# A change to a kernel

A Trainium2 kernel in raw Bass. Each change is traced through the code before it is run; then its result is given, and at the end why.

## The inputs

From the reference program:

~~~python
kernel_name = 'mk_conv_seq_d1_conv_nhwc96_fe286c'
_drawn_inputs = setup_inputs
def setup_inputs(seed: int = 0):
    np.random.seed(seed)
    _w = jnp.asarray
    def _rec_inputs():
        import jax
        import jax.numpy as jnp
        _gk = jax.random.key(seed)
        x = -9.26e-05 + 0.9999 * jax.random.normal(jax.random.fold_in(_gk, 1), (8, 512, 96, 96), jnp.float32)
        return x
    x = _rec_inputs()
    def _L0_conv_setup():
        import jax, jax.numpy as jnp
        import numpy as np
        B, C, H, W = (8, 512, 96, 96)
        CQ = C // 8
        NEG = jnp.float32(1e+30)
        ks = jax.random.split(jax.random.key(seed), 8)
        s = 0.05
        return {'x': jax.random.normal(ks[0], (B, C, H, W), jnp.float32), 'Wq': jax.random.normal(ks[1], (CQ, C), jnp.float32) * s, 'bq': jnp.zeros((CQ,), jnp.float32), 'Wk': jax.random.normal(ks[2], (CQ, C), jnp.float32) * s, 'bk': jnp.zeros((CQ,), jnp.float32), 'Wv': jax.random.normal(ks[3], (C, C), jnp.float32) * s, 'bv': jnp.zeros((C,), jnp.float32), 'gamma': jnp.full((1,), 0.1, jnp.float32)}
    _L0_conv_all = _L0_conv_setup()
    _L0_conv_in = {k: v for k, v in _L0_conv_all.items() if k in ('Wq', 'bq', 'Wk', 'bk', 'Wv', 'bv', 'gamma', )}
    del _L0_conv_all
    return {
        "x": x,
        "L0_conv_Wq": _L0_conv_in["Wq"],
        "L0_conv_bq": _L0_conv_in["bq"],
        "L0_conv_Wk": _L0_conv_in["Wk"],
        "L0_conv_bk": _L0_conv_in["bk"],
        "L0_conv_Wv": _L0_conv_in["Wv"],
        "L0_conv_bv": _L0_conv_in["bv"],
        "L0_conv_gamma": _L0_conv_in["gamma"],
    }
def setup_inputs(seed=0):
    import zlib
    import numpy as np
    out = dict(_drawn_inputs(seed))
    spreads = {'L0_conv_bq': (0.0, 0.321), 'L0_conv_bk': (0.0, 0.8), 'L0_conv_bv': (0.0, 0.8)}
    factors = {}
    for name, (base, spread) in spreads.items():
        noise = np.random.default_rng([zlib.crc32(name.encode()), seed]).standard_normal(out[name].shape)
        drawn = base * np.exp(spread * noise) if base else spread * noise
        out[name] = jnp.asarray(drawn.astype(out[name].dtype))
    for name, factor in factors.items():
        out[name] = (out[name] * factor).astype(out[name].dtype)
    return out
~~~

## The kernel

This version passes the check below. Parts that the changes do not touch are left out, as marked.

~~~python
from contextlib import ExitStack
import concourse.bass as bass
from concourse import mybir
ALU = mybir.AluOpType
ACT = mybir.ActivationFunctionType
AX_X = mybir.AxisListType.X
AX_XY = mybir.AxisListType.XY
F32 = mybir.dt.float32
F32R = mybir.dt.float32r
P = 128
N = 96
POS = N * N
ROWS = 4
CP = ROWS * N
CHUNKS = N // ROWS
ERING = 4
# ... lines 17 to 19 left out
PIECES = N // PIECE
PROLOGUE_PIECES = 3
# ... lines 22 to 28 stand in the diff
A_FIRST, A_LAST = 6, 17
B_FIRST, B_LAST = 18, 22
B_EACH = 5
def a_chunks(n):
    return [2 * (n - A_FIRST), 2 * (n - A_FIRST) + 1] if A_FIRST <= n <= A_LAST else []
# ... lines 34 to 38 left out
def criss_cross_attention(nc, x, x_col, x_row, wqk_t, wv_t, bqk, bv, gamma, out):
    B = x.shape[0]
    C = wv_t.shape[0]
    CT = C // P
    CQ = wqk_t.shape[1] // 2
    assert x.shape[1] == CHUNKS and x.shape[2] == P and x.shape[3] == CT * CP and 2 * CQ == P
    HALVES = 2
    halves = [slice(h * CT // HALVES, (h + 1) * CT // HALVES) for h in range(HALVES)]
# ... lines 47 to 49 left out
    with ctx:
        def sb(name, shape, dt=F32, at=None):
            return (at or ctx).enter_context(nc.sbuf_tensor(name, shape, dt))
        def sem(name):
            return ctx.enter_context(nc.semaphore(name))
        with ExitStack() as s1:
            XA = sb("XA", [P, 2, CT, CP], F32, s1)
            Sx = sb("Sx", [P, 2, CT, CP], F32R, s1)
            E = sb("E", [P, ERING, CP], F32, s1)
            KQ = sb("KQ", [P, POS], F32, s1)
# ... lines 60 to 68 left out
        Y = sb("Y", [P, CHUNKS + 1, CT, CP])
        SX_SLOTS, E_SLOT, KQ_SLOT, KG_SLOT = (2, 3), 4, 5, 11
        Wv_hi = sb("Wv_hi", [P, CT, C], F32R)
        Wv_lo = sb("Wv_lo", [P, CT, C], F32R)
        Wqk_hi = sb("Wqk_hi", [P, CT, P], F32R)
        Wqk_lo = sb("Wqk_lo", [P, CT, P], F32R)
        XT = sb("XT", [P, XRING, PIECE, C])
        with ExitStack() as s3:
            raw_v = sb("raw_v", [P, CT, C], F32, s3)
# ... lines 78 to 84 stand in the diff
        F = sb("F", [P, 2, BLOCKS, N])
        ident = sb("ident", [N, N])
        bqk_sb = sb("bqk_sb", [P, 1])
# ... lines 88 to 94 stand in the diff
            return XA_first[:, m % 4 - 2, :, :] if a == 0 and m % 4 >= 2 else XA[:, m % 2, :, :]
        def sx(a, m):
            return Sx_first if a == 0 and m % 2 else Sx
        def split_halves(a):
            return halves if a else [halves[0], slice(CT // HALVES, CT - 1)]
        def qk_ps(a, m):
            return bank[3] if a == 0 and m % 2 else bank[5]
        def er_ps(a, m):
            return bank[4] if a == 0 and m % 2 else bank[6]
        def turns(a):
            return 2 if a == 0 else 1
# ... lines 106 to 116 left out
        def no_keys(i):
            return slice(N, P) if p_buffer(i) % 2 else slice(0, BLOCK)
        def by_row(at):
            return at.rearrange("p (b r f) -> p r b f", b=BLOCKS, r=ROWS)
        def by_block(at):
            return at.rearrange("p (b r f) -> p b r f", b=BLOCKS, r=ROWS)
        def per_block(at):
            return at.rearrange("k (p q) -> k q p", q=BLOCKS).unsqueeze(2).to_broadcast((N, BLOCKS, COPIES, BLOCK))
# ... lines 125 to 143 stand in the diff
        c_moved_dve, c_moved_act, r_added = sem("c_moved_dve"), sem("c_moved_act"), sem("r_added")
        y_hi_made, y_lo_made, y_half_used = sem("y_hi_made"), sem("y_lo_made"), sem("y_half_used")
        proj_summed, out_made = sem("proj_summed"), sem("out_made")
        xres_in = [sem(f"xres_in{j}") for j in range(2)]
# ... lines 148 to 156 stand in the diff
        def e_no(a, i):
# ... lines 158 to 163 stand in the diff
            return i % PRING if i >= CHUNKS else i % PRING_C
        def p_loads(b, i):
# ... lines 166 to 173 left out
        def out_landed(eng, b, n):
            if n == CHUNKS - 1:
                eng.wait_ge(last_stored, past(last_stored, 16 * CT * (b + 1)))
            else:
                each = (CHUNKS - n % 2) // 2
                eng.wait_ge(out_stored[n % 2], past(out_stored[n % 2], 16 * (b * each + n // 2 + 1)))
        def e_landed(eng, a, i):
            eng.wait_ge(e_stored[i % ERING], past(e_stored[i % ERING], 16 * (a * (2 * CHUNKS // ERING) + i // ERING + 1)))
# ... lines 182 to 188 left out
        def _(sp):
            for s in by_dma:
                sp.sem_inc(s, START[s])
            def load_xa(a, m):
                if m >= 2:
                    sp.wait_ge(x_lo_made, past(x_lo_made, (a * CHUNKS + m - 1) * HALVES))
# ... lines 195 to 197 left out
            def load_xa_first(m):
                if m >= 4:
                    sp.wait_ge(x_lo_made, past(x_lo_made, (m - 3) * HALVES))
                    sp.wait_ge(qk_summed, past(qk_summed, m - 3))
                sp.dma_start(xa(0, m).rearrange("p t n -> p (t n)"), x[0, m, :, :]).then_inc(xa_first_in[m % 4], 16)
            def store_row_energies(a, m):
                sp.wait_ge(e_exped, past(e_exped, e_no(a, m)))
                sp.dma_start(e_dram[1, a, m, :, :, :].rearrange("b i x -> i b x"),
                             E[0:N, m % ERING, :].rearrange("p (b x) -> p b x", b=BLOCKS))\
                    .then_inc(e_stored[m % ERING], 16)
# ... lines 208 to 237 left out
            def store_out(b, n):
                sp.wait_ge(out_made, past(out_made, (b * CHUNKS + n + 1) * CT))
                sp.dma_start(out[b, n, :, :], Y[:, out_slot(n), :, :].rearrange("p t n -> p (t n)"))\
                    .then_inc(out_stored[n % 2], 16)
            def store_last(b, c):
                n = CHUNKS - 1
                sp.wait_ge(out_made, past(out_made, (b * CHUNKS + n) * CT + c + 1))
                sp.dma_start(out[b, n, :, c * CP:(c + 1) * CP], Y[:, out_slot(n), c, :]).then_inc(last_stored, 16)
# ... lines 246 to 261 left out
            def row_stage(b, more):
                load_xres(b, 0)
                load_p(b, CHUNKS + 4)
                for n in range(CHUNKS):
                    a_now = a_chunks(n) if more else []
                    b_now = b_groups(n) if more else []
                    if n + 1 < CHUNKS:
                        load_xres(b, n + 1)
                    elif more:
                        load_p(b + 1, PRING)
# ... lines 272 to 279 stand in the diff
                        load_xt(b, 1, 2 * n + 6)
                    if n + 5 < CHUNKS:
                        load_p(b, CHUNKS + n + 5)
# ... lines 283 to 289 stand in the diff
                        store_row_energies(b + 1, CHUNKS - 1)
                    for g in b_now[:3]:
# ... lines 292 to 294 left out
                    else:
                        for c in range(CT - 1 if more else CT):
# ... lines 297 to 301 left out
            def prologue():
                sp.dma_start(raw_qk[:, :, :], wqk_t.rearrange("(t p) n -> p t n", p=P)).then_inc(wqk_in, 16)
                load_xa_first(0)
                sp.dma_start(bqk_sb[:, :], bqk).then_inc(small_in, 16)
# ... lines 306 to 309 left out
                for m in range(CHUNKS):
                    if m + 4 == CHUNKS:
                        sp.dma_start(raw_v[:, :, :], wv_t.rearrange("(t p) n -> p t n", p=P)).then_inc(wv_in, 16)
                        sp.wait_ge(zeros_made, 3)
# ... lines 314 to 328 left out
            def last(b):
# ... lines 330 to 335 left out
        def _(pool):
            for s in by_pool:
                pool.sem_inc(s, START[s])
            def gather_k(a, g):
                if g == 0:
                    pool.wait_ge(kq_evicted, past(kq_evicted, (a + 1) * CHUNKS))
                    pool.wait_ge(kg_zeroed, a + 1)
                pool.wait_ge(e_summed, past(e_summed, e_no(a, CHUNKS + g - 2)))
                src = KQ[0:CQ, :].rearrange("p (h w) -> p w h", w=N)[:, g * ROWS:(g + 1) * ROWS, :]
                nc.gpsimd.tensor_copy(Kg[0:CQ, g % 2, :].rearrange("p (w h) -> p w h", w=ROWS), src)\
                    .then_inc(k_gathered, 1)
            def zero_kg(a, before=True):
                if before:
                    out_landed(pool, a - 1, KG_SLOT)
                    pool.wait_ge(p_scaled, past(p_scaled, p_no(a - 1, CHUNKS + B_FIRST + 3)))
                nc.gpsimd.memset(Kg[CQ:P, :, :], 0.0).then_inc(kg_zeroed, 1)
                pool.wait_ge(kg_zeroed, a + 1)
            def mask(a, g):
                pool.wait_ge(e_exped, past(e_exped, e_no(a, CHUNKS + g)))
                at = by_block(E[0:N, g % ERING, :])
                nc.gpsimd.affine_select(out=at, in_=at, compare_op=ALU.not_equal, fill=0.0, base=0,
                                        pattern=[[-BLOCK, BLOCKS], [0, ROWS], [-1, BLOCK]], channel_multiplier=1)\
                    .then_inc(c_masked, 1)
            def scale(b, i):
                along, n = i // CHUNKS, i % CHUNKS
                if n == 0:
                    pool.wait_ge(f_made, past(f_made, b * 2 + along + 1))
                pool.wait_ge(p_in[p_buffer(i)], past(p_in[p_buffer(i)], 16 * p_loads(b, i)))
                f = F[:, along, :, n * ROWS:(n + 1) * ROWS].unsqueeze(3).to_broadcast((P, BLOCKS, ROWS, BLOCK))
                at = by_block(weights(i))
                nc.gpsimd.tensor_tensor(at, at, f, ALU.mult).then_inc(p_scaled, 1)
            def column_stage(b):
                for i in range(PRING):
# ... lines 369 to 385 stand in the diff
                        gather_k(b + 1, 1)
                    for g in b_now[:3]:
                        if g + 2 < CHUNKS:
                            gather_k(b + 1, g + 2)
# ... lines 390 to 395 stand in the diff
                        mask(b + 1, g)
            def prologue():
                nc.gpsimd.memset(ident[:, :], 0.0).then_inc(ident_made, 1)
                pool.wait_ge(ident_made, 1)
                nc.gpsimd.affine_select(out=ident[:, :], in_=ident[:, :], compare_op=ALU.not_equal, fill=1.0,
                                        base=0, pattern=[[-1, N]], channel_multiplier=1).then_inc(ident_made, 1)
# ... lines 402 to 407 stand in the diff
                pool.wait_ge(zeros_made, 3)
                zero_kg(0, before=False)
# ... lines 410 to 418 left out
            def last(b):
# ... lines 420 to 423 left out
        def _(act):
            for s in by_act:
                act.sem_inc(s, START[s])
            def round_x(a, m):
# ... lines 428 to 434 left out
                for h, cts in enumerate(split_halves(a)):
                    if h == 0:
                        act.wait_ge(x_half_used, past(x_half_used, a * CHUNKS + m + 1 - turns(a)))
                    else:
                        act.wait_ge(qk_summed, past(qk_summed, a * CHUNKS + m + 1 - turns(a)))
                    nc.scalar.activation(sx(a, m)[:, 0, cts, :], xa(a, m)[:, cts, :], ACT.Copy).then_inc(x_hi_made, 1)
            def evict_kq(a, m, before=True):
                ps = qk_ps(a, m)
                act.wait_ge(qk_summed, past(qk_summed, a * CHUNKS + m + 1))
                act.wait_ge(e_summed, past(e_summed, e_no(a, m - 2)))
                if m % 4 == 0 and before:
                    out_landed(act, a - 1, KQ_SLOT + m // 4)
# ... lines 447 to 452 stand in the diff
            def exponentials(a, i):
                act.wait_ge(e_shifted, past(e_shifted, shift_no(a, i)))
                at = E[0:N, i % ERING, :]
# ... lines 456 to 469 stand in the diff
                    act.wait_ge(kq_evicted, past(kq_evicted, (a + 1) * CHUNKS))
                act.wait_ge(e_summed, past(e_summed, e_no(a, CHUNKS + g - 2)))
                src = KQ[CQ:P, :].rearrange("p (h w) -> p w h", w=N)[:, g * ROWS:(g + 1) * ROWS, :]
                nc.scalar.activation(Q[0:CQ, g % 2, :].rearrange("p (w h) -> p w h", w=ROWS), src, ACT.Copy)\
                    .then_inc(q_gathered, 1)
            def move_column(b, i):
                act.wait_ge(o_summed, past(o_summed, o_no(b, i)))
# ... lines 477 to 487 stand in the diff
                        act.wait_ge(proj_summed, past(proj_summed, (b * CHUNKS + n) * CT))
                    nc.scalar.activation(Sy[:, 0, cts, :], Y[:, n + 1, cts, :], ACT.Copy).then_inc(y_hi_made, 1)
            def choose_factors(a):
                act.wait_ge(e_summed, past(e_summed, e_no(a, 2 * CHUNKS - 1)))
                nc.scalar.activation(Kg[0:N, 0, :].rearrange("k (q b p) -> k q b p", q=BLOCKS, b=COPIES),
                                     per_block(ident[:, :]), ACT.Copy).then_inc(f_chooser, 1)
            def factors(a):
                act.wait_ge(st_step, a * 7 + 3)
                nc.scalar.activation(st[0:N, 1:3, :], st[0:N, 1:3, :], ACT.Exp).then_inc(st_exped, 1)
            def column_stage(b):
                for j in range(2):
                    out_landed(act, b - 1, CHUNKS - 3 + j)
                act.wait_ge(y_lo_made, past(y_lo_made, b * CHUNKS * HALVES))
                for i in range(ERING):
                    e_landed(act, b, 2 * CHUNKS - ERING + i)
                act.wait_ge(f_made, past(f_made, b * 2 + 2))
                for g in range(CHUNKS):
                    move_column(b, g * ROWS + 1)
                    move_column(b, g * ROWS + 3)
                    if b == 0 and g in V_HI_GROUPS:
                        round_v(V_HI_GROUPS.index(g))
            def row_stage(b, more):
                round_y(b, 0)
                for n in range(CHUNKS):
# ... lines 512 to 535 stand in the diff
                            gather_q(b + 1, g + 2)
                        exponentials(b + 1, CHUNKS + g)
                if more:
                    choose_factors(b + 1)
                    factors(b + 1)
            def prologue():
                act.wait_ge(wqk_in, 16)
                nc.scalar.activation(Wqk_hi[:, :, :], raw_qk[:, :, :], ACT.Copy).then_inc(w_hi_made, 1)
                round_x(0, 0)
                round_x(0, 1)
                act.wait_ge(small_in, 48)
                for m in range(CHUNKS):
                    evict_kq(0, m, before=False)
                    if m + 2 < CHUNKS:
                        round_x(0, m + 2)
                    if m:
# ... lines 552 to 565 left out
            def last(b):
# ... lines 567 to 570 left out
        def _(dve):
            for s in by_dve:
                dve.sem_inc(s, START[s])
            def low_x(a, m):
                for h, cts in enumerate(split_halves(a)):
                    dve.wait_ge(x_hi_made, past(x_hi_made, (a * CHUNKS + m) * HALVES + h + 1))
                    nc.vector.tensor_tensor(sx(a, m)[:, 1, cts, :], xa(a, m)[:, cts, :],
                                            sx(a, m)[:, 0, cts, :].bitcast(F32), ALU.subtract).then_inc(x_lo_made, 1)
            def low_y(b, n, h):
                dve.wait_ge(y_hi_made, past(y_hi_made, (b * CHUNKS + n) * HALVES + h + 1))
                nc.vector.tensor_tensor(Sy[:, 1, halves[h], :], Y[:, n + 1, halves[h], :],
                                        Sy[:, 0, halves[h], :].bitcast(F32), ALU.subtract).then_inc(y_lo_made, 1)
# ... lines 583 to 586 left out
            def shift(a, i, before=True):
                along, n = 1 - i // CHUNKS, i % CHUNKS
                src = er_ps(a, n) if along else ec_ps[n % 2]
                ps = src[0:N, 0:CP].rearrange("p (r n) -> p r n", r=ROWS)
                m = mx(along)[:, n * ROWS:(n + 1) * ROWS]
                dve.wait_ge(e_summed, past(e_summed, e_no(a, i)))
                if i == CHUNKS and before:
                    out_landed(dve, a - 1, KG_SLOT)
                nc.vector.tensor_reduce(m, ps, AX_X, ALU.max, negate=True).then_inc(e_maxed, 1)
                if i == 0 and before:
                    out_landed(dve, a - 1, E_SLOT)
                e_landed(dve, a, i - ERING)
                dve.wait_ge(e_maxed, past(e_maxed, e_no(a, i)))
# ... lines 600 to 610 stand in the diff
                    dve.wait_ge(e_exped, past(e_exped, e_no(a, i)))
                else:
                    dve.wait_ge(c_masked, past(c_masked, a * CHUNKS + n + 1))
                nc.vector.tensor_reduce(zs(along)[:, n * ROWS:(n + 1) * ROWS], by_row(E[0:N, i % ERING, :]), AX_XY, ALU.add)\
                    .then_inc(z_summed, 1)
            def factors(a, before=True):
                dve.wait_ge(st_turned, a + 1)
                dve.wait_ge(e_maxed, past(e_maxed, e_no(a, 2 * CHUNKS - 1)))
# ... lines 619 to 622 left out
                nc.vector.tensor_tensor(st[0:N, 1, :], st[0:N, 0, :], mx(0), ALU.subtract).then_inc(st_step, 1)
                nc.vector.tensor_tensor(st[0:N, 2, :], st[0:N, 0, :], st_ps[:, 0, :], ALU.subtract).then_inc(st_step, 1)
            def factors_of_columns(a):
# ... lines 626 to 628 left out
                dve.wait_ge(z_summed, past(z_summed, shift_no(a, 2 * CHUNKS - 1)))
                nc.vector.tensor_tensor(st[0:N, 0, :], st[0:N, 1, :], zs(0), ALU.mult).then_inc(st_step, 1)
                dve.wait_ge(st_step, steps + 5)
                nc.vector.tensor_tensor(st[0:N, 0, :], st[0:N, 0, :], st[0:N, 3, :], ALU.add).then_inc(st_step, 1)
# ... lines 633 to 641 left out
            def take_factors(a, along):
                dve.wait_ge(f_turned, a * 2 + along + 1)
                dve.wait_ge(p_scaled, past(p_scaled, p_no(a, -1)))
                nc.vector.tensor_copy(F[:, along, :, :], f_ps[along].rearrange("p (q n) -> p q n", q=BLOCKS))\
                    .then_inc(f_made, 1)
# ... lines 647 to 651 left out
            def move_column(b, i):
                dve.wait_ge(o_summed, past(o_summed, o_no(b, i)))
                to = Y[:, 1:, :, :].rearrange("p n t (r w) -> p t n r w", w=N)[:, :, :, :, i]
                nc.vector.tensor_copy(to, oc_ps[i % CBANKS][:, 0:CT * N].rearrange("p (t n r) -> p t n r", t=CT, r=ROWS))\
                    .then_inc(c_moved_dve, 1)
            def add_row(b, n, r):
                i = n * ROWS + r
                dve.wait_ge(o_summed, past(o_summed, o_no(b, N + i)))
                at = Y[:, n + 1, :, r * N:(r + 1) * N]
                nc.vector.tensor_tensor(at, or_ps[i % RBANKS][:, 0:CT * N].rearrange("p (t n) -> p t n", t=CT), at,
                                        ALU.add).then_inc(r_added, 1)
            def finish(b, n, c):
# ... lines 664 to 667 left out
                at = Y[:, out_slot(n), c, :]
                nc.vector.scalar_tensor_tensor(at, proj_ps[c % 2][:, 0:CP], bv_sb[:, c:c + 1], at,
                                               op0=ALU.add, op1=ALU.add).then_inc(out_made, 1)
# ... lines 671 to 682 left out
            def row_stage(b, more):
                turn(b, CHUNKS + 1)
                dve.wait_ge(c_moved_act, past(c_moved_act, (b + 1) * (N // 2)))
                dve.wait_ge(c_moved_dve, past(c_moved_dve, (b + 1) * (N // 2)))
# ... lines 687 to 695 left out
                for n in range(CHUNKS):
                    a_now = a_chunks(n) if more else []
                    b_now = b_groups(n) if more else []
                    turn_now = more and n == CHUNKS - 1
# ... lines 700 to 703 left out
                    finish(b, n, 0)
                    if more and n + 1 == A_FIRST:
# ... lines 706 to 714 stand in the diff
                        sum_z(b + 1, 2 * CHUNKS - 1)
                        factors_of_columns(b + 1)
# ... lines 717 to 720 left out
                    if b_now:
                        shift(b + 1, CHUNKS + b_now[1])
                        sum_z(b + 1, CHUNKS + b_now[0])
                    if n + 3 < CHUNKS:
                        turn(b, CHUNKS + n + 3)
                    finish(b, n, 2)
# ... lines 727 to 733 stand in the diff
                    if turn_now:
                        turn(b + 1, 0)
# ... lines 736 to 746 left out
                    if b_now and CHUNKS - 1 not in b_now:
                        shift(b + 1, CHUNKS + b_now[3])
                        sum_z(b + 1, CHUNKS + b_now[2])
# ... lines 750 to 755 stand in the diff
            def prologue():
                dve.wait_ge(w_hi_made, 1)
                nc.vector.tensor_tensor(Wqk_lo[:, :, :], raw_qk[:, :, :], Wqk_hi[:, :, :].bitcast(F32),
                                        ALU.subtract).then_inc(w_lo_made, 1)
# ... lines 760 to 785 left out
            def last(b):
# ... lines 787 to 790 left out
        def _(pe):
            for s in by_pe:
                pe.sem_inc(s, START[s])
            def project_kq(a, m):
                ps = qk_ps(a, m)
                pe.wait_ge(kq_evicted, past(kq_evicted, a * CHUNKS + m + 1 - turns(a)))
                if m == 0:
                    pe.wait_ge(f_made, past(f_made, a * 2))
                for ct in range(CT):
                    if ct % (CT // HALVES) == 0:
                        pe.wait_ge(x_lo_made, past(x_lo_made, (a * CHUNKS + m) * HALVES + ct // (CT // HALVES) + 1))
                    if a == 0 and ct == CT - 1:
                        last = nc.tensor.matmul(ps[:, 0:CP], raw_qk[:, ct, :], xa(a, m)[:, ct, :], start=False, stop=True)
                        continue
                    for n, (w, lo) in enumerate(((Wqk_hi, 0), (Wqk_hi, 1), (Wqk_lo, 0))):
                        last = nc.tensor.matmul(ps[:, 0:CP], w[:, ct, :], sx(a, m)[:, lo, ct, :],
                                                start=(ct == 0 and n == 0), stop=(ct == CT - 1 and n == 2))
# ... lines 808 to 824 stand in the diff
                pe.wait_ge(k_gathered, past(k_gathered, a * CHUNKS + g + 1))
                if a and g < 2:
                    pe.wait_ge(e_exped, past(e_exped, e_no(a, CHUNKS - 1)))
                else:
                    pe.wait_ge(e_shifted, past(e_shifted, shift_no(a, CHUNKS + g - 2)))
                for r in range(ROWS):
                    last = nc.tensor.matmul(ec_ps[g % 2][0:N, r * N:(r + 1) * N], Q[:, g % 2, r * N:(r + 1) * N],
                                            Kg[:, g % 2, r * N:(r + 1) * N], start=True, stop=True)
                last.then_inc(e_summed, 1)
            def turn_stats(a):
                if a == 0:
                    pe.wait_ge(z_summed, past(z_summed, shift_no(a, CHUNKS - 1)))
                else:
                    pe.wait_ge(e_exped, past(e_exped, e_no(a, CHUNKS - 1)))
                pe.wait_ge(r_added, past(r_added, a * N))
                nc.tensor.transpose(st_ps[:, 0, :], mx(1), ident[:, :])
                nc.tensor.transpose(st_ps[:, 1, :], zs(1), ident[:, :]).then_inc(st_turned, 1)
            def turn_factors(a, along):
# ... lines 843 to 845 left out
                for q in range(BLOCKS):
                    last = nc.tensor.matmul(f_ps[along][:, q * N:(q + 1) * N], Kg[0:N, along, q * P:(q + 1) * P],
                                            ident[:, :] if along else st[0:N, 1, :], start=True, stop=True)
                last.then_inc(f_turned, 1)
            def attend_column(b, g, r):
                i = g * ROWS + r
                j, u = i // PIECE, i % PIECE
                if r == 0:
                    pe.wait_ge(p_turned, past(p_turned, p_no(b, g)))
# ... lines 855 to 857 left out
                moved = c_moved_act if r % 2 else c_moved_dve
                pe.wait_ge(moved, past(moved, b * (N // 2) + (i - CBANKS) // 2 + 1))
                for ct in range(CT):
                    last = nc.tensor.matmul(oc_ps[i % CBANKS][:, ct * N:(ct + 1) * N],
                                            XT[:, j % XRING, u, ct * P:(ct + 1) * P], Pt[:, g % 2, r * N:(r + 1) * N],
                                            start=True, stop=True)
                last.then_inc(o_summed, 1)
            def attend_row(b, n, r):
                i = n * ROWS + r
                j, u = i // PIECE, i % PIECE
                if r == 0:
                    pe.wait_ge(p_turned, past(p_turned, p_no(b, CHUNKS + n)))
                if u == 0:
                    p = x_piece(b, 1, j)
                    pe.wait_ge(xt_in[p % XRING], past(xt_in[p % XRING], 16 * (p // XRING + 1)))
                if i == 0:
# ... lines 874 to 880 stand in the diff
                    last = nc.tensor.matmul(or_ps[i % RBANKS][:, ct * N:(ct + 1) * N],
                                            XT[:, j % XRING, u, ct * P:(ct + 1) * P],
                                            Pt[:, n % 2, r * N:(r + 1) * N], start=True, stop=True)
                last.then_inc(o_summed, 1)
            def project(b, n, c):
                pe.wait_ge(out_made, past(out_made, (b * CHUNKS + n) * CT + c - 1))
                at = slice(c * P, (c + 1) * P)
                for ct in range(CT):
                    if c == 0 and ct % (CT // HALVES) == 0:
                        pe.wait_ge(y_lo_made, past(y_lo_made, (b * CHUNKS + n) * HALVES + ct // (CT // HALVES) + 1))
                    for k, (w, lo) in enumerate(((Wv_hi, 0), (Wv_hi, 1), (Wv_lo, 0))):
                        last = nc.tensor.matmul(proj_ps[c % 2][:, 0:CP], w[:, ct, at], Sy[:, lo, ct, :],
                                                start=(ct == 0 and k == 0), stop=(ct == CT - 1 and k == 2))
                    if c == CT - 1 and ct == CT // HALVES - 1:
                        last.then_inc(y_half_used, 1)
                last.then_inc(proj_summed, 1)
            def column_stage(b):
                pe.wait_ge(r_added, past(r_added, b * N))
# ... lines 899 to 901 left out
            def row_stage(b, more):
                for n in range(2):
                    for r in range(ROWS):
# ... lines 905 to 907 left out
                for n in range(CHUNKS):
                    a_now = a_chunks(n) if more else []
                    b_now = b_groups(n) if more else []
                    turn_now = more and n == CHUNKS - 1
# ... lines 912 to 919 stand in the diff
                        turn_stats(b + 1)
                    project(b, n, 1)
                    if a_now:
                        project_kq(b + 1, a_now[1])
                    if b_now:
# ... lines 925 to 931 stand in the diff
                        turn_factors(b + 1, 0)
# ... lines 933 to 938 left out
                    if b_now:
                        column_energies(b + 1, b_now[3])
# ... lines 941 to 946 stand in the diff
                pe.wait_ge(w_lo_made, 1)
                project_kq(0, 0)
                pe.wait_ge(zeros_made, 1)
# ... lines 950 to 956 stand in the diff
                turn_stats(0)
# ... lines 958 to 962 left out
            def last(b):
# ... lines 964 to 966 left out
def kernel(**inputs):
# ... lines 968 to 973 left out
    arrays = {
        "x": np.ascontiguousarray(x.reshape(B, C // P, P, CHUNKS, CP).transpose(0, 3, 2, 1, 4))
               .reshape(B, CHUNKS, P, C // P * CP),
# ... lines 977 to 980 left out
        "bqk": np.concatenate([w["L0_conv_bk"], w["L0_conv_bq"]])[:, None],
# ... lines 982 to 988 stand in the diff
    r = run_bass_kernel_spmd(nc, [{f"in_{k}": a for k, a in arrays.items()}], core_ids=[0])
    o = r.results[0]["out"].reshape(B, CHUNKS, P, C // P, CP)
    return np.ascontiguousarray(o.transpose(0, 3, 2, 1, 4)).reshape(B, C, H, W)
~~~

## The check

Each version is built for the chip and then run in the instruction-level simulator with its race detector on. The run must end, and the outputs must be finite and agree with the reference within bounds. A version can fail by a data race, a semaphore race, a deadlock, NaN or inf, wrong values, a read of memory that it has not written, or a refusal by the build. The simulator fills memory that was never written with NaN and refuses most reads of bytes that still belong to an earlier tile. The race detector takes semaphore waits and drains, with what follows from them, as order. Queue order serves between TensorE's matmuls and transposes, except in the row-tile case below; on another engine it does not order a compute instruction's write after an earlier compute instruction's read, whatever the distance. It also counts as data races, when nothing orders them, two engines on one PSUM bank and 32-partition quadrant, reads included; two matmuls from different row tiles of one tiling mode into one bank and quadrant; and two Pool instructions in which different Q7 cores both read or both write the same 16 partitions, the cores being counted from each operand's start partition. A wait on an engine's compute instruction covers its earlier compute instructions. Most reads of SBUF or PSUM bytes last written under another tensor's name are refused, padding included.

## Change 1, to the kernel above

~~~diff
--- before.py
+++ after.py
@@ -22,7 +22,7 @@
 V_HI_GROUPS, V_LO_GROUPS = (4, 6, 8, 10), (5, 7, 9, 11)
 XRING = 6
 CBANKS = 4
-RBANKS = 4
+RBANKS = 3
 BLOCK = 32
 BLOCKS = N // BLOCK
 COPIES = P // BLOCK
@@ -78,7 +78,11 @@
         Sy = sb("Sy", [P, 2, CT, CP], F32R)
         Pe = sb("Pe", [P, PRING, CP])
         Pt = sb("Pt", [P, 2, CP])
+        with ExitStack() as s5:
+            sb("below_split", [P, CP], F32, s5)
+            q_split = sb("q_split", [P, CP], F32R, s5)
         Q = sb("Q", [P, 2, CP])
+        k_split = sb("k_split", [P, 2, CP], F32R)
         with ExitStack() as s4:
             mx_r = sb("mx_r", [N, N], F32, s4)
             zs_r = sb("zs_r", [N, N], F32, s4)
@@ -88,7 +92,8 @@
         gamma_sb = sb("gamma_sb", [P, 1])
         bv_sb = sb("bv_sb", [P, CT])
         bank = [ctx.enter_context(nc.psum_tensor(f"bank{i}", [P, 512], F32)) for i in range(8)]
-        oc_ps, or_ps, proj_ps = (*bank[0:3], bank[5]), (bank[7], *bank[0:3]), bank[3:5]
+        oc_ps, or_ps, proj_ps = (*bank[0:3], bank[5]), (bank[7], *bank[0:2]), bank[3:5]
+        er_halves = (bank[6], bank[2])
         ec_ps, st_ps = bank[5:7], bank[7][0:N, 0:2 * N].rearrange("p (k n) -> p k n", k=2)
         f_ps = (bank[6][:, 0:BLOCKS * N], bank[7][:, 2 * N:(2 + BLOCKS) * N])
         def xa(a, m):
@@ -125,19 +130,19 @@
         wqk_in, wv_in, small_in = sem("wqk_in"), sem("wv_in"), sem("small_in")
         w_hi_made, w_lo_made, gbv_made = sem("w_hi_made"), sem("w_lo_made"), sem("gbv_made")
         ident_made, zeros_made = sem("ident_made"), sem("zeros_made")
-        kg_zeroed = sem("kg_zeroed")
+        kg_zeroed, k_zeroed = sem("kg_zeroed"), sem("k_zeroed")
         xa_in = [sem(f"xa_in{j}") for j in range(2)]
         xa_first_in = [sem(f"xa_first_in{j}") for j in range(4)]
         x_hi_made, x_lo_made, x_half_used = sem("x_hi_made"), sem("x_lo_made"), sem("x_half_used")
         qk_summed, kq_evicted = sem("qk_summed"), sem("kq_evicted")
         q_gathered, k_gathered = sem("q_gathered"), sem("k_gathered")
+        kq_low_made, k_copied, e_added = sem("kq_low_made"), sem("k_copied"), sem("e_added")
         e_summed, e_maxed, e_shifted = sem("e_summed"), sem("e_maxed"), sem("e_shifted")
         e_exped, c_masked, z_summed = sem("e_exped"), sem("c_masked"), sem("z_summed")
         e_stored = [sem(f"e_stored{j}") for j in range(ERING)]
         st_turned, st_step, st_exped = sem("st_turned"), sem("st_step"), sem("st_exped")
         f_chooser, f_ready, f_turned, f_made = sem("f_chooser"), sem("f_ready"), sem("f_turned"), sem("f_made")
         p_in = [sem(f"p_in{j}") for j in range(PRING_C)]
-        q_zeroed = sem("q_zeroed")
         p_scaled, p_turned = sem("p_scaled"), sem("p_turned")
         xt_in = [sem(f"xt_in{j}") for j in range(XRING)]
         o_summed = sem("o_summed")
@@ -148,9 +153,9 @@
         out_stored, last_stored = [sem(f"out_stored{j}") for j in range(2)], sem("last_stored")
         by_dma = (*xa_in, *xa_first_in, *e_stored, *p_in, *xt_in, *xres_in, *out_stored, last_stored)
         by_pe = (x_half_used, qk_summed, e_summed, o_summed, y_half_used, proj_summed)
-        by_act = (x_hi_made, kq_evicted, q_gathered, e_exped, c_moved_act, y_hi_made)
-        by_dve = (x_lo_made, e_maxed, e_shifted, z_summed, p_turned, c_moved_dve, r_added, y_lo_made, out_made, f_made)
-        by_pool = (k_gathered, c_masked, p_scaled)
+        by_act = (x_hi_made, kq_evicted, k_copied, q_gathered, e_exped, c_moved_act, y_hi_made)
+        by_dve = (x_lo_made, e_added, e_maxed, e_shifted, z_summed, p_turned, c_moved_dve, r_added, y_lo_made, out_made, f_made)
+        by_pool = (kq_low_made, k_gathered, c_masked, p_scaled)
         START = {**{s: 16 for s in by_dma}, **{s: 8 for s in (*by_pe, *by_act, *by_dve, *by_pool)}}
         def past(s, n):
             return n + START[s]
@@ -158,6 +163,8 @@
             return a * (2 * CHUNKS) + i + 1
         def shift_no(a, i):
             return i + 1 if a == 0 else (a + 1) * CHUNKS + i - CHUNKS + 1
+        def split_no(a, m):
+            return (a - 1) * CHUNKS + m + 1
         def p_no(b, i):
             return b * (2 * CHUNKS) + i + 1
         def p_buffer(i):
@@ -272,8 +279,8 @@
                     if more and n + 2 == A_FIRST:
                         load_xa(b + 1, 0)
                         load_xa(b + 1, 1)
-                    if a_now and a_now[0]:
-                        store_row_energies(b + 1, a_now[0] - 1)
+                    if more and A_FIRST < n <= A_LAST + 1:
+                        store_row_energies(b + 1, 2 * (n - A_FIRST) - 2)
                     if a_now and a_now[0] + 2 < CHUNKS:
                         load_xa(b + 1, a_now[0] + 2)
                     if 2 * n + 6 < PIECES:
@@ -283,7 +290,8 @@
                     if more and n == CHUNKS - 2:
                         first_loads(b + 1)
                     if a_now:
-                        store_row_energies(b + 1, a_now[0])
+                        if a_now[0]:
+                            store_row_energies(b + 1, a_now[0] - 1)
                         if a_now[1] + 2 < CHUNKS:
                             load_xa(b + 1, a_now[1] + 2)
                     if b_now and b_now[0] == 0:
@@ -369,17 +377,20 @@
                     scale(b, i)
                 for g in range(CHUNKS):
                     scale(b, g + PRING)
-            def zero_q(b):
-                pool.wait_ge(p_turned, past(p_turned, p_no(b, CHUNKS - 1)))
-                pool.wait_ge(p_scaled, past(p_scaled, p_no(b, CHUNKS + 3)))
-                nc.gpsimd.memset(Q[CQ:P, 0, :], 0.0).then_inc(q_zeroed, 1)
-                pool.wait_ge(q_zeroed, b + 1)
+            def low_kq(a, m):
+                pool.wait_ge(kq_evicted, past(kq_evicted, a * CHUNKS + m + 1))
+                at = slice(m * CP, (m + 1) * CP)
+                nc.gpsimd.tensor_tensor(q_split[CQ:P, :], KQ[CQ:P, at], k_split[CQ:P, 0, :].bitcast(F32), ALU.subtract)\
+                    .then_inc(kq_low_made, 1)
+                nc.gpsimd.tensor_tensor(k_split[0:CQ, 1, :], KQ[0:CQ, at], k_split[0:CQ, 0, :].bitcast(F32), ALU.subtract)\
+                    .then_inc(kq_low_made, 1)
             def row_stage(b, more):
                 scale(b, CHUNKS + 3)
-                if more:
-                    zero_q(b)
                 for n in range(CHUNKS):
+                    a_now = a_chunks(n) if more else []
                     b_now = b_groups(n) if more else []
+                    if a_now:
+                        low_kq(b + 1, a_now[0])
                     if b_now and b_now[0] == 0:
                         zero_kg(b + 1)
                         gather_k(b + 1, 0)
@@ -390,6 +401,8 @@
                         mask(b + 1, g)
                     if n + 4 < CHUNKS:
                         scale(b, CHUNKS + n + 4)
+                    if a_now:
+                        low_kq(b + 1, a_now[1])
                     for g in b_now[3:]:
                         if g + 2 < CHUNKS:
                             gather_k(b + 1, g + 2)
@@ -402,6 +415,8 @@
                 pool.wait_ge(ident_made, 2)
                 nc.gpsimd.memset(Q[CQ:P, :, :], 0.0).then_inc(zeros_made, 1)
                 pool.wait_ge(zeros_made, 1)
+                nc.gpsimd.memset(k_split[CQ:P, 1, :], 0.0).then_inc(k_zeroed, 1)
+                pool.wait_ge(k_zeroed, 1)
                 nc.gpsimd.memset(Pe[:, :, :], 0.0).then_inc(zeros_made, 1)
                 pool.wait_ge(zeros_made, 2)
                 nc.gpsimd.memset(XT[:, :, :, :], 0.0).then_inc(zeros_made, 1)
@@ -447,6 +462,22 @@
                 nc.scalar.activation(KQ[:, m * CP:(m + 1) * CP], ps[:, 0:CP], ACT.Identity, bias=bqk_sb[:, :])
                 nc.scalar.activation(Q[0:CQ, m % 2, :], ps[CQ:P, 0:CP], ACT.Identity, bias=bqk_sb[CQ:P, :])\
                     .then_inc(kq_evicted, 1)
+            def keep_kq(a, m):
+                act.wait_ge(qk_summed, past(qk_summed, a * CHUNKS + m + 1))
+                if m % 4 == 0:
+                    out_landed(act, a - 1, KQ_SLOT + m // 4)
+                nc.scalar.activation(KQ[:, m * CP:(m + 1) * CP], qk_ps(a, m)[:, 0:CP], ACT.Identity, bias=bqk_sb[:, :])
+            def round_kq(a, m):
+                ps = qk_ps(a, m)
+                act.wait_ge(e_summed, past(e_summed, e_no(a, m - 1)))
+                if m == 0:
+                    act.wait_ge(p_turned, past(p_turned, p_no(a - 1, CHUNKS - 1)))
+                nc.scalar.activation(k_split[:, 0, :], ps[:, 0:CP], ACT.Identity, bias=bqk_sb[:, :])
+                nc.scalar.activation(q_split[0:CQ, :], ps[CQ:P, 0:CP], ACT.Identity, bias=bqk_sb[CQ:P, :])\
+                    .then_inc(kq_evicted, 1)
+            def copy_k(a, m):
+                act.wait_ge(kq_low_made, past(kq_low_made, split_no(a, m) * 2 - 1))
+                nc.scalar.activation(k_split[CQ:P, 0, :], KQ[0:CQ, m * CP:(m + 1) * CP], ACT.Copy).then_inc(k_copied, 1)
             def round_v(ct):
                 act.wait_ge(wv_in, 16)
                 nc.scalar.activation(Wv_hi[:, ct, :], raw_v[:, ct, :], ACT.Copy).then_inc(w_hi_made, 1)
@@ -456,14 +487,9 @@
                 nc.scalar.activation(at, at, ACT.Exp).then_inc(e_exped, 1)
             def row_exponentials(a, m):
                 act.wait_ge(e_maxed, past(e_maxed, e_no(a, m)))
-                if m == 0:
-                    out_landed(act, a - 1, E_SLOT)
-                e_landed(act, a, m - ERING)
                 for r in range(ROWS):
-                    at = slice(m * ROWS + r, m * ROWS + r + 1)
-                    last = nc.scalar.activation(by_row(E[0:N, m % ERING, :])[:, r, :, :],
-                                                er_ps(a, m)[0:N, r * N:(r + 1) * N].rearrange("p (b f) -> p b f", b=BLOCKS),
-                                                ACT.Exp, bias=mx_r[:, at], accum_out=zs_r[:, at])
+                    at, row = slice(m * ROWS + r, m * ROWS + r + 1), by_row(E[0:N, m % ERING, :])[:, r, :, :]
+                    last = nc.scalar.activation(row, row, ACT.Exp, bias=mx_r[:, at], accum_out=zs_r[:, at])
                 last.then_inc(e_exped, 1)
             def gather_q(a, g):
                 if g == 0:
@@ -477,11 +503,12 @@
                 to = Y[:, 1:, :, :].rearrange("p n t (r w) -> p t n r w", w=N)[:, :, :, :, i]
                 nc.scalar.activation(to, oc_ps[i % CBANKS][:, 0:CT * N].rearrange("p (t n r) -> p t n r", t=CT, r=ROWS),
                                      ACT.Copy).then_inc(c_moved_act, 1)
-            def round_y(b, n):
+            def round_y(b, n, hs=range(HALVES)):
                 act.wait_ge(r_added, past(r_added, b * N + (n + 1) * ROWS))
                 if n == 0:
                     act.wait_ge(o_summed, past(o_summed, o_no(b, N - 1)))
-                for h, cts in enumerate(halves):
+                for h in hs:
+                    cts = halves[h]
                     if h == 0:
                         act.wait_ge(y_half_used, past(y_half_used, b * CHUNKS + n))
                     else:
@@ -512,24 +539,37 @@
                     a_now = a_chunks(n) if more else []
                     b_now = b_groups(n) if more else []
                     if a_now:
-                        evict_kq(b + 1, a_now[0])
+                        keep_kq(b + 1, a_now[0])
                         round_x(b + 1, a_now[1])
-                        row_exponentials(b + 1, a_now[0])
-                        evict_kq(b + 1, a_now[1])
+                        round_kq(b + 1, a_now[0])
+                        if a_now[0]:
+                            row_exponentials(b + 1, a_now[0] - 1)
+                        copy_k(b + 1, a_now[0])
+                        keep_kq(b + 1, a_now[1])
                     if more and n + 1 == A_FIRST:
                         round_x(b + 1, 0)
                     if a_now and a_now[1] + 1 < CHUNKS:
                         round_x(b + 1, a_now[1] + 1)
+                    if a_now:
+                        round_kq(b + 1, a_now[1])
+                        row_exponentials(b + 1, a_now[0])
                     if b_now and b_now[0] == 0:
                         gather_q(b + 1, 0)
                         gather_q(b + 1, 1)
+                    unattended = n + 1 < CHUNKS <= n + 2
                     for g in b_now[:3]:
                         if g + 2 < CHUNKS:
                             gather_q(b + 1, g + 2)
+                        if unattended and g == b_now[2]:
+                            round_y(b, n + 1, (0,))
                         exponentials(b + 1, CHUNKS + g)
-                    if n + 1 < CHUNKS:
+                    if unattended and b_now:
+                        round_y(b, n + 1, (1,))
+                    elif n + 1 < CHUNKS:
                         round_y(b, n + 1)
                     if a_now:
+                        copy_k(b + 1, a_now[1])
+                    if more and n == A_LAST:
                         row_exponentials(b + 1, a_now[1])
                     for g in b_now[3:]:
                         if g + 2 < CHUNKS:
@@ -600,11 +640,19 @@
                 nc.vector.tensor_tensor(by_row(E[0:N, i % ERING, :]), ps.rearrange("p r (b f) -> p r b f", b=BLOCKS),
                                         m.unsqueeze(2).unsqueeze(3).to_broadcast((N, ROWS, BLOCKS, BLOCK)),
                                         ALU.add).then_inc(e_shifted, 1)
-            def maximum(a, m):
+            def add_energies(a, m):
                 dve.wait_ge(e_summed, past(e_summed, e_no(a, m)))
-                nc.vector.tensor_reduce(mx_r[:, m * ROWS:(m + 1) * ROWS],
-                                        er_ps(a, m)[0:N, 0:CP].rearrange("p (r n) -> p r n", r=ROWS), AX_X, ALU.max,
-                                        negate=True).then_inc(e_maxed, 1)
+                if m == 0:
+                    out_landed(dve, a - 1, E_SLOT)
+                e_landed(dve, a, m - ERING)
+                to = by_row(E[0:N, m % ERING, :])
+                for k, ps in enumerate(er_halves):
+                    parts = ps[0:N, 0:2 * HALVES * N].rearrange("p (r h n) -> p r n h", r=2, h=HALVES)
+                    nc.vector.tensor_reduce(to[:, 2 * k:2 * k + 2, :, :], parts, AX_X, ALU.add)\
+                        .then_inc(e_added, 1)
+                dve.wait_ge(e_added, past(e_added, split_no(a, m) * 2))
+                nc.vector.tensor_reduce(mx_r[:, m * ROWS:(m + 1) * ROWS], to, AX_XY, ALU.max, negate=True)\
+                    .then_inc(e_maxed, 1)
             def sum_z(a, i):
                 along, n = 1 - i // CHUNKS, i % CHUNKS
                 if along:
@@ -706,9 +754,10 @@
                         low_x(b + 1, 0)
                     if b_now and b_now[0]:
                         sum_z(b + 1, CHUNKS + b_now[0] - 1)
+                    if a_now and a_now[0]:
+                        add_energies(b + 1, a_now[0] - 1)
                     if a_now:
                         low_x(b + 1, a_now[1])
-                        maximum(b + 1, a_now[0])
                     if b_now:
                         shift(b + 1, CHUNKS + b_now[0])
                     if turn_now:
@@ -727,7 +776,7 @@
                     if a_now:
                         if a_now[1] + 1 < CHUNKS:
                             low_x(b + 1, a_now[1] + 1)
-                        maximum(b + 1, a_now[1])
+                        add_energies(b + 1, a_now[0])
                     if b_now:
                         shift(b + 1, CHUNKS + b_now[2])
                         sum_z(b + 1, CHUNKS + b_now[1])
@@ -750,6 +799,8 @@
                     if n + 2 < CHUNKS:
                         add_row(b, n + 2, 2)
                         add_row(b, n + 2, 3)
+                    if more and n == A_LAST:
+                        add_energies(b + 1, a_now[1])
                     for g in b_now[4:]:
                         shift(b + 1, CHUNKS + g)
                         sum_z(b + 1, CHUNKS + g - 1)
@@ -808,17 +859,23 @@
                     if ct == CT // HALVES - 1:
                         last.then_inc(x_half_used, 1)
                 last.then_inc(qk_summed, 1)
-            def row_energies(a, m):
-                pe.wait_ge(kq_evicted, past(kq_evicted, a * CHUNKS + m + 1))
-                if a == 0:
-                    pe.wait_ge(e_shifted, past(e_shifted, shift_no(a, m - turns(a))))
-                else:
-                    pe.wait_ge(e_exped, past(e_exped, e_no(a, m - 1)))
-                if m == 0 and a:
-                    pe.wait_ge(q_zeroed, a)
+            def row_energies(m):
+                pe.wait_ge(kq_evicted, past(kq_evicted, m + 1))
+                pe.wait_ge(e_shifted, past(e_shifted, shift_no(0, m - turns(0))))
                 for r in range(ROWS):
-                    last = nc.tensor.matmul(er_ps(a, m)[0:N, r * N:(r + 1) * N], Q[:, m % 2, r * N:(r + 1) * N],
+                    last = nc.tensor.matmul(er_ps(0, m)[0:N, r * N:(r + 1) * N], Q[:, m % 2, r * N:(r + 1) * N],
                                             KQ[:, m * CP + r * N:m * CP + (r + 1) * N], start=True, stop=True)
+                last.then_inc(e_summed, 1)
+            def split_row_energies(a, m):
+                pe.wait_ge(k_copied, past(k_copied, split_no(a, m)))
+                pe.wait_ge(kq_low_made, past(kq_low_made, split_no(a, m) * 2))
+                pe.wait_ge(e_added, past(e_added, split_no(a, m - 1) * 2))
+                if a == 1 and m == 0:
+                    pe.wait_ge(k_zeroed, 1)
+                for r in range(ROWS):
+                    at, to = slice(r * N, (r + 1) * N), slice(r % 2 * HALVES * N, (r % 2 + 1) * HALVES * N)
+                    last = nc.tensor.matmul(er_halves[r // 2][0:N, to].rearrange("p (h n) -> p h n", h=HALVES),
+                                            q_split[:, at], k_split[:, :, at], start=True, stop=True)
                 last.then_inc(e_summed, 1)
             def column_energies(a, g):
                 pe.wait_ge(q_gathered, past(q_gathered, a * CHUNKS + g + 1))
@@ -874,7 +931,7 @@
                     pe.wait_ge(f_made, past(f_made, b * 2 + 2))
                 elif i < RBANKS:
                     moved = c_moved_dve if i % 2 else c_moved_act
-                    pe.wait_ge(moved, past(moved, (b + 1) * (N // 2) - (RBANKS - 1 - i) // 2 - (1 - i % 2)))
+                    pe.wait_ge(moved, past(moved, (b + 1) * (N // 2) - (CBANKS - 1 - i) // 2 - (1 - i % 2)))
                 else:
                     pe.wait_ge(r_added, past(r_added, b * N + i - RBANKS + 1))
                 for ct in range(CT):
@@ -912,8 +969,8 @@
                     if a_now:
                         project_kq(b + 1, a_now[0])
                     project(b, n, 0)
-                    if a_now:
-                        row_energies(b + 1, a_now[0])
+                    if a_now and a_now[0]:
+                        split_row_energies(b + 1, a_now[0] - 1)
                     if b_now:
                         column_energies(b + 1, b_now[0])
                     if more and n == CHUNKS - 2:
@@ -925,7 +982,7 @@
                         column_energies(b + 1, b_now[1])
                     project(b, n, 2)
                     if a_now:
-                        row_energies(b + 1, a_now[1])
+                        split_row_energies(b + 1, a_now[0])
                     if b_now:
                         column_energies(b + 1, b_now[2])
                     if turn_now:
@@ -941,6 +998,8 @@
                     if n + 2 < CHUNKS:
                         attend_row(b, n + 2, 2)
                         attend_row(b, n + 2, 3)
+                    if more and n == A_LAST:
+                        split_row_energies(b + 1, a_now[1])
                     for g in b_now[4:]:
                         column_energies(b + 1, g)
             def prologue():
@@ -950,7 +1009,7 @@
                 for m in range(CHUNKS):
                     if m + 1 < CHUNKS:
                         project_kq(0, m + 1)
-                    row_energies(0, m)
+                    row_energies(m)
                 for g in range(CHUNKS):
                     column_energies(0, g)
                 pe.wait_ge(ident_made, 2)
@@ -982,7 +1041,7 @@
         "bv": np.ascontiguousarray(w["L0_conv_bv"].reshape(C // P, P).T),
         "gamma": w["L0_conv_gamma"][None, :],
     }
-    nc = bacc.Bacc("TRN2", target_bir_lowering=False, num_devices=1, dynamic_dma_scratch_size=2048)
+    nc = bacc.Bacc("TRN2", target_bir_lowering=False, num_devices=1, dynamic_dma_scratch_size=1024)
     args = [nc.dram_tensor(f"in_{k}", a.shape, F32, kind="ExternalInput").ap() for k, a in arrays.items()]
     out = nc.dram_tensor("out", arrays["x"].shape, F32, kind="ExternalOutput").ap()
     criss_cross_attention(nc, *args, out)
~~~

### Trace

1. The hunks in order.
 - RBANKS goes from 4 to 3.
 - `below_split` and `q_split` are made inside scope `s5`, before Q. `k_split` is made after Q.
 - or_ps becomes banks 7, 0, 1, and er_halves is banks 6 and 2.
 - Semaphores k_zeroed, kq_low_made, k_copied and e_added are added, and q_zeroed goes. `split_no` counts chunks from batch 1.
 - SP stores row energies one chunk later.
 - Pool loses zero_q, gains low_kq, and clears `k_split[CQ:P, 1, :]` in the prologue.
 - ACT evicts by keep_kq, round_kq and copy_k. Its row exponentials work in place in E, and round_y may run in halves.
 - DVE's maximum becomes add_energies.
 - PE gets split_row_energies for a >= 1. `row_energies(m)` is left for batch 0.
 - The attend_row count uses CBANKS. The DMA scratch goes from 2048 to 1024.

2. Space. Y takes 25*4*384*4 = 153600. Wv takes 16384 and Wqk 4096. XT with two rows per piece (load_xt at 2n+6, two pieces a chunk) takes 24576, and Sy 12288. The column stage scales up to CHUNKS-1+PRING and the row stage starts at CHUNKS+3, so PRING = 3 and Pe = 4608. Pt is 3072, Q 3072, k_split 3072, F 2304 and ident 384. These sum to 227456. The small vectors at 32 bytes each add 96, and 1024 of scratch gives 228576, against 229376. At the old scratch it would be 229600. Left-out lines may hold more, but nothing printed overflows, and the scratch cut matches the need.

3. Row banks. With i = 1, attend_row writes bank 0, last held by column 92 (DVE move 92/2+1 = 47). The wait is 48 - (4-1-1)//2 - 0 = 47. With i = 2 it is bank 1 and column 93, ACT move 47. The wait is 48 - 0 - 1 = 47. With i = 3, bank 7 waits for r_added 1. Middle i = 50 uses bank 1 and waits for 48 adds, so row 47, also bank 1. Last i = 95 waits for 93, so row 92, which is bank 1 too. Is bank 2 free for energies? Its last column, 94, was moved before the DVE row stage, which waits for both move counts. DVE's own order of add_energies and `r_added`, with PE's wait on `r_added`, puts the later column stage after DVE's reads. The banks hold.

4. Split arithmetic. round_kq writes k_split slot 0 with [k_hi; q_hi] and q_split[0:64] with q_hi. low_kq first makes q_lo = KQ[CQ:P] - q_hi in q_split[64:128], then k_lo in k_split[0:64, 1]. May copy_k overwrite q_hi too early? It waits for `split_no(a, m) * 2 - 1`, which is the first Pool op. For a=1, m=0 that is 1, and for m=1 it is 3. k_split is then [k_hi; k_hi], [k_lo; 0], and the matmul gives q_hi k_hi + q_lo k_hi beside q_hi k_lo. The sum over h is the wanted energy. Each op uses one partition range on inputs and output, and each moving operand is 2*96 = 192 columns, below 512.

5. Order round the split buffers. round_kq(m) waits for e_summed of m-1, so q_split and k_split have been read. PE waits for k_copied, both kq_low_made counts and e_added of m-1. add_energies waits for e_summed and for the E slot's store, then its reduce waits for 2 e_added per chunk. KQ is written by keep_kq ahead of round_kq on ACT, and the wait on kq_evicted covers it.

6. Is there a cycle? Take n = 7 (a_now = [2, 3]). PE runs project_kq(2), project 0, split(1); k_copied(1) came at n = 6. ACT's round_kq(2) needs split(1), then row_exponentials(1) needs DVE add_energies(1), which stands before low_x(3). PE's project_kq(3) needs round_kq(2) and low_x(3). split(2) needs copy_k(2), which ACT issues before keep_kq(3). ACT's round_kq(3) needs split(2), and round_x(4) is ahead of it, so DVE's low_x(4) then add_energies(2) can go. At n = 17, split(23) follows copy_k(23), and DVE and ACT finish it there. At n = 6 the m-1 parts are skipped. No loop appears in the printed order.

7. Removing zero_q. Slot 0 of Q evidently serves as the fourth column weight buffer; the `weights` lines are left out. Its upper half is then finite weights under the name Q. column_energies multiplies them by Kg[CQ:P], zeroed by zero_kg for each batch, so slot 0 gives zero. Rows 96 to 127 keep their prologue zeros, since scaling keeps zero at zero.

8. Slot 1 of Q. Where does q_split lie? Scope `s5` places below_split (1536 bytes) and then q_split (1536 bytes), and closes. Q then takes those 3072 bytes, just as F takes those of mx_r and zs_r. So q_split is Q[:, 1, :]. Who writes its upper 64 partitions for batch a = 1? The prologue memset `Q[CQ:P, :, :]` comes first, then 24 times `q_split[CQ:P, :]` in low_kq, last at m = 23, n = 17. The removed zero_q touched only slot 0. gather_q writes `Q[0:CQ, g % 2, :]`, the lower half only.

9. Who reads it? In the row stage of b = 0, n = 18, g = 1, column_energies reads `Q[:, g % 2, r * N:(r + 1) * N]` over all 128 partitions. Partitions 64 to 127 of slot 1 were last written as q_split, and are read as Q. Kg's zeros would make the value harmless, and the order is sound (gather_q(1) waits for e_summed of row chunk 23), so neither a wrong value nor a race results. The check, though, refuses most reads of bytes last written under another tensor's name. No printed line rewrites Q[CQ:P, 1, :] between. g = 0 passes because below_split is never written.

10. The opposite direction: q_split is fully rewritten (round_kq lower, low_kq upper) before PE reads it, and mx_r's span is written before its reads. Only the slot 1 upper half is left exposed.

11. Weighing: banks, counts, arithmetic and queue order close. The one fault is the full-height read of Q slot 1 at the first odd column group of batch 1, on every schedule. The forecast is a refused read of another tensor's data, reached after batch 0's prologue and column stage run clean.

Verdict before the run: it reads memory that it has not written, or goes out of bounds (chance of passing: 8 in 100).

### Result

The version was refused by the build.

~~~text
AssertionError: memset: ap has dtype dt.float32r, which MEMSET cannot write (the compiler back end fails NEFF generation with NCC_IXCG864, an ISA check); memset a float32 bitcast of the access pattern instead, ap.bitcast(dt.float32), which fills it with the constant's float32 bits (a float32r matmul truncates the low 12 mantissa bits of whatever the tile holds)
  line 343, in criss_cross_attention: @block.gpsimd
  line 437, in _: batches(pool, prologue, whole, last)
  line 190, in batches: prologue()
  line 418, in prologue: nc.gpsimd.memset(k_split[CQ:P, 1, :], 0.0).then_inc(k_zeroed, 1)
~~~

## Trying a fix

The message names the added Pool prologue line `nc.gpsimd.memset(k_split[CQ:P, 1, :], 0.0)`. `k_split` is allocated as F32R, so its access pattern is float32r, which MEMSET cannot write. The other printed memsets write F32 tensors. The zeros are needed beneath k_lo, so a repair must fill the same bytes, here through a float32 view.

Two later faults also need mending. Step 9 found `Q[CQ:P, 1, :]` read after `q_split` last wrote it; clearing it in `zero_kg`, after row chunk 23, restores Q's name before `gather_k` starts. `low_kq` starts its first operands at partition 64, so cores 0 to 3 serve partitions that cores 4 to 7 serve in `scale`. The removed `zero_q` waited on both sides; `low_kq` does not, and needs both waits.

~~~diff
--- before.py
+++ after.py
@@ -357,4 +357,6 @@
                     out_landed(pool, a - 1, KG_SLOT)
                     pool.wait_ge(p_scaled, past(p_scaled, p_no(a - 1, CHUNKS + B_FIRST + 3)))
+                    pool.wait_ge(e_summed, past(e_summed, e_no(a, CHUNKS - 1)))
+                    nc.gpsimd.memset(Q[CQ:P, 1, :], 0.0)
                 nc.gpsimd.memset(Kg[CQ:P, :, :], 0.0).then_inc(kg_zeroed, 1)
                 pool.wait_ge(kg_zeroed, a + 1)
@@ -379,4 +381,5 @@
                     scale(b, g + PRING)
             def low_kq(a, m):
+                pool.wait_ge(p_scaled, past(p_scaled, p_no(a - 1, CHUNKS + A_FIRST + 3 + (m + 1) // 2)))
                 pool.wait_ge(kq_evicted, past(kq_evicted, a * CHUNKS + m + 1))
                 at = slice(m * CP, (m + 1) * CP)
@@ -385,4 +388,5 @@
                 nc.gpsimd.tensor_tensor(k_split[0:CQ, 1, :], KQ[0:CQ, at], k_split[0:CQ, 0, :].bitcast(F32), ALU.subtract)\
                     .then_inc(kq_low_made, 1)
+                pool.wait_ge(kq_low_made, past(kq_low_made, split_no(a, m) * 2))
             def row_stage(b, more):
                 scale(b, CHUNKS + 3)
@@ -416,5 +420,5 @@
                 nc.gpsimd.memset(Q[CQ:P, :, :], 0.0).then_inc(zeros_made, 1)
                 pool.wait_ge(zeros_made, 1)
-                nc.gpsimd.memset(k_split[CQ:P, 1, :], 0.0).then_inc(k_zeroed, 1)
+                nc.gpsimd.memset(k_split[CQ:P, 1, :].bitcast(F32), 0.0).then_inc(k_zeroed, 1)
                 pool.wait_ge(k_zeroed, 1)
                 nc.gpsimd.memset(Pe[:, :, :], 0.0).then_inc(zeros_made, 1)
~~~

The float32 view removes the refused dtype and writes the same zeros. The `p_scaled` wait names a scale already issued: CHUNKS + n + 3 for even m, CHUNKS + n + 4 for odd m. Row chunk 23 is summed at n = 17, before `zero_kg` at n = 18, so neither wait should close a cycle. Space is unchanged. The remaining risks are the new DVE reduction, whose output is shaped unlike its reduced input, and something in left-out lines. Chance of passing: 70 in 100.

The patched version passed the check.

The run confirms that the float32 view removes the refusal and that the version as patched passes; it was not run on a chip. The patch cures the fault for the check. The added `Q` clear and the two waits in `low_kq` were not tested alone, so neither is proven necessary. The two waits rule out overlap between the first subtraction of `low_kq` and the `scale` calls on either side of it. The closing wait counts both subtractions, while only the first one uses `q_split[CQ:P, :]`; the lower count would do for it.

## Why change 1 failed

The deciding rule comes from the message: the builder tests a memset's output dtype while it traces the instruction, and a bitcast changes only the dtype under which the same bytes are filled. Before the change the printed Pool prologue had no memset on a float32r tensor, and the removed `zero_q` cleared `Q`, made with the default dtype. The refusal precedes the simulator, so it judged nothing later in the change.

On a chip. The build refuses this version, so no program exists and nothing reaches a chip.

The trace in hindsight. Step 1 listed the clearing of `k_split[CQ:P, 1, :]`, and step 4 used its result as `[k_lo; 0]`. No step asked whether a memset may have that output dtype, although both subtractions in `low_kq` bitcast their float32r input. Step 4 checked the operands only for partitions and column counts, and its claim that each op uses one partition range on inputs and output is itself false: `copy_k` reads `KQ[0:CQ, ...]` and writes `k_split[CQ:P, 0, :]`, and the second activation of `round_kq` reads `ps[CQ:P, 0:CP]` and writes `q_split[0:CQ, :]`. The passing run refused neither.

Steps 8 and 9 followed stale `q_split` bytes read as `Q[:, 1, :]` in `column_energies`. The printed lines support that as a later fault, but no run showed it: the build stopped first, and the patched version clears those bytes under the name `Q`. Step 11 was false in calling this the one fault and in expecting batch 0's prologue to run clean.

Step 5 missed the Pool cores. `scale` works from partition 0 and `q_split[CQ:P, :]` from 64, with no wait on `p_scaled` between them in the change. That is a likely race, also not shown by a run, and the patched version orders the two. Step 2's byte sums recount correctly.

To carry over. When a change adds a tensor declared float32r, check every instruction that writes it against its output dtype: a memset needs a float32 bitcast of the pattern or another writer. Settle such operand rules before following faults that only a run could reach.
